# A change to a kernel

A Trainium2 kernel in Tile for eight cores. Each change is traced through the code before it is run; then its result is given, and at the end why.

## The inputs

From the reference program:

~~~python
kernel_name = 'mk_adaln_d1_jaxref_r4_ee8f5a'
_drawn_inputs = setup_float32
def setup_float32(seed: int=0):
    np.random.seed(seed)
    _w = jnp.asarray
    def _L0_attn_setup():
        import jax, jax.numpy as jnp
        import numpy as np
        DIM = 256
        HEADS = 16
        HEAD_DIM = DIM // HEADS
        SCALE = float(HEAD_DIM ** (-0.25))
        ROPE_BASE = 10000.0
        def apply_rope(x):
            B, N, H, D = x.shape
            half = D // 2
            inv_freq = 1.0 / ROPE_BASE ** (jnp.arange(half, dtype=jnp.float32) / half)
            freqs = jnp.arange(N, dtype=jnp.float32)[:, None] * inv_freq[None, :]
            cos = jnp.cos(freqs)[None, :, None, :].astype(x.dtype)
            sin = jnp.sin(freqs)[None, :, None, :].astype(x.dtype)
            x1, x2 = (x[..., :half], x[..., half:])
            return jnp.concatenate([x1 * cos - x2 * sin, x1 * sin + x2 * cos], axis=-1)
        key = jax.random.key(0)
        k1, k2, k3 = jax.random.split(key, 3)
        x = jax.random.normal(k1, (4, 1024, DIM), dtype=jnp.float32)
        w_qkv = jax.random.normal(k2, (DIM, 3 * DIM), dtype=jnp.float32) * 0.02
        w_out = jax.random.normal(k3, (DIM, DIM), dtype=jnp.float32) * 0.02
        return {'x': x, 'w_qkv': w_qkv, 'w_out': w_out}
    _L0_attn_in = _L0_attn_setup()
    def _L0_ffn_setup():
        import jax, jax.numpy as jnp
        import numpy as np
        B, S, D, H, E = (2, 512, 256, 1024, 8)
        key = jax.random.key(0)
        k0, k1, k2, k3 = jax.random.split(key, 4)
        x = jax.random.normal(k0, (B, S, D), dtype=jnp.float32)
        router_w = jax.random.normal(k1, (E, D), dtype=jnp.float32) * 0.02
        w1 = jax.random.normal(k2, (E, D, H), dtype=jnp.float32) * 0.02
        w2 = jax.random.normal(k3, (E, H, D), dtype=jnp.float32) * 0.02
        return {'x': x, 'router_w': router_w, 'w1': w1, 'w2': w2}
    _L0_ffn_in = _L0_ffn_setup()
    _L0_c = _w((lambda *s: np.random.randn(*s).astype(np.float32) * 0.05)(8, 256))
    _L0_wmod = _w((lambda *s: np.random.randn(*s).astype(np.float32) * 0.05)(256, 6 * 256) * 256 ** (-0.5))
    _d = {'L0_attn_x': _L0_attn_in['x'], 'L0_attn_w_qkv': _L0_attn_in['w_qkv'], 'L0_attn_w_out': _L0_attn_in['w_out'], 'L0_ffn_router_w': _L0_ffn_in['router_w'], 'L0_ffn_w1': _L0_ffn_in['w1'], 'L0_ffn_w2': _L0_ffn_in['w2'], 'L0_c': _L0_c, 'L0_wmod': _L0_wmod}
    _x0 = _d['L0_attn_x']
    _d['L0_attn_x'] = jax.random.normal(jax.random.fold_in(jax.random.key(0), 1), (8, 512, 256), dtype=_x0.dtype)
    del _x0
    return _d
def setup_float32(seed=0):
    import zlib
    import numpy as np
    out = dict(_drawn_inputs(seed))
    spreads = {}
    factors = {'L0_attn_w_qkv': 8.0,
     'L0_attn_w_out': 8.0,
     'L0_ffn_router_w': 3.299,
     'L0_ffn_w1': 2.946,
     'L0_ffn_w2': 2.867,
     'L0_c': 2.839,
     'L0_wmod': 2.832}
    for name, (base, spread) in spreads.items():
        noise = np.random.default_rng([zlib.crc32(name.encode()), seed]).standard_normal(out[name].shape)
        drawn = base * np.exp(spread * noise) if base else spread * noise
        out[name] = jnp.asarray(drawn.astype(out[name].dtype))
    for name, factor in factors.items():
        out[name] = (out[name] * factor).astype(out[name].dtype)
    return out
def setup_inputs():
    return {k: jnp.asarray(v).astype(jnp.bfloat16) for k, v in setup_float32(0).items()}
~~~

## The kernel

This version passes the check below. Parts that the changes do not touch are left out, as marked.

~~~python
import contextlib
import numpy as np
import concourse.bass as bass
import concourse.tile as tile
from concourse import mybir
from concourse.kernels.custom_comms.operand import get_peer_info
from concourse.libnrt import PhysicalAddress, logical_to_physical_core_id
F32 = mybir.dt.float32
I32 = mybir.dt.int32
U32 = mybir.dt.uint32
BF16 = mybir.dt.bfloat16
ALU = mybir.AluOpType
ACT = mybir.ActivationFunctionType
AX = mybir.AxisListType
P = 128
NT = 4
H = 16
E = 8
# ... lines 19 to 39 stand in the diff
def _consts():
    import ml_dtypes
    p = np.arange(P)
    cols = {}
    cols["ident"] = np.eye(P)
    cols["tri"] = (p[:, None] <= p[None, :]).astype(np.float32)
    cols["tris"] = (p[:, None] < p[None, :]).astype(np.float32)
    cols["ones"] = np.ones((P, P))
    cols["kident"] = -1000 * np.eye(P)
    cols["iota"] = np.broadcast_to(np.arange(CAP)[None, :], (P, CAP))
    bd = np.zeros((P, 8, 17))
    for h in range(8):
        bd[16 * h : 16 * h + 16, h, :] = 1
    cols["bd"] = bd.reshape(P, 136)
    inv = 1.0 / 10000.0 ** (np.arange(8, dtype=np.float32) / 8)
    fr = np.arange(512, dtype=np.float32)[:, None] * inv[None, :].astype(np.float32)
    co, si = 0.5 * np.cos(fr), 0.5 * np.sin(fr)
# ... lines 57 to 59 left out
    cols = {k: cols[k] for k in ("ident", "ones", "cos", "sin", "bd", "tri", "tris", "kident", "iota")}
# ... lines 61 to 79 left out
    return cb, off, cf, foff
def kernel(tc, ins, outs):
    nc = tc.nc
    x_d = ins["L0_attn_x"][0]
    c_d = ins["L0_c"]
    out_d = outs[0]
    cb_np, off, cf_np, foff = _consts()
    cb_d = nc.inline_tensor(cb_np, name="kconst_b")
# ... lines 88 to 94 stand in the diff
        xv = x_d.rearrange("(i p) d -> p i d", p=P)
        nc.sync.dma_start(out=xb[:, 0:2], in_=xv[:, 0:2])
        ccol = wp.tile([P, 2], BF16, name="ccol")
        nc.scalar.dma_start(out=ccol[:], in_=c_d[0, :].rearrange("(k p) -> p k", p=P))
        cb = wp.tile([P, cb_np.shape[1]], BF16, name="cb")
        nc.gpsimd.dma_start(out=cb[:, 0:256], in_=cb_d[:, 0:256])
        nc.sync.dma_start(out=xb[:, 2:4], in_=xv[:, 2:4])
        wm = fr.tile([P, 2, 1536], BF16, name="wm")
        wmv = ins["L0_wmod"].rearrange("(k p) n -> p k n", p=P)
        nc.sync.dma_start(out=wm[:, :, 0:512], in_=wmv[:, :, 0:512])
        wqkv = fr.tile([P, 2, 768], BF16, name="wqkv")
# ... lines 106 to 109 left out
        cf = wp.tile([P, cf_np.shape[1]], F32, name="cf")
        nc.gpsimd.dma_start(out=cf[:], in_=cf_d[:, :])
        nc.sync.dma_start(out=wm[:, :, 512:1536], in_=wmv[:, :, 512:1536])
        wo = fr.tile([P, 2, 256], BF16, name="wo")
        nc.sync.dma_start(out=wo[:], in_=ins["L0_attn_w_out"].rearrange("(k p) n -> p k n", p=P))
        rw = wp.tile([E, 256], BF16, name="rw")
        nc.sync.dma_start(out=rw[:], in_=ins["L0_ffn_router_w"][:, :])
        w1 = wp.tile([P, E, 2, 1024], BF16, name="w1")
        w2 = wp.tile([P, E, 8, 256], BF16, name="w2")
# ... lines 119 to 126 left out
        qT = fr.tile([P, 2, 512], BF16, name="qT")
        kE = fr.tile([P, 2, 512], BF16, name="kE")
        kO = fr.tile([P, 2, 512], BF16, name="kO")
        hT = fr.tile([P, 2, 512], BF16, name="hT")
        vx = [fr.tile([P, H, 17], BF16, name=f"vx{i}") for i in range(NT)]
        for i in range(NT):
            nc.gpsimd.memset(vx[i][:, :, 16:17], 1.0)
        eps = wp.tile([P, 1], F32, name="eps")
# ... lines 135 to 141 stand in the diff
        wog = fr.tile([P, 2, 256], BF16, name="wog")
        mv1 = fr.tile([P, NT, 2], F32, name="mv1")
        mv2 = fr.tile([P, NT, 2], F32, name="mv2")
        rs1 = fr.tile([P, NT], F32, name="rs1")
        rs2 = fr.tile([P, NT], F32, name="rs2")
        lg = wp.tile([P, NT, E], F32, name="lg")
        mx = wp.tile([P, NT, 8], F32, name="mx")
        m2 = wp.tile([P, NT, 8], F32, name="m2")
        mk = wp.tile([P, NT, E], F32, name="mk")
        sel = wp.tile([P, NT, E], BF16, name="sel")
        pc = wp.tile([P, NT, 2 * E], F32, name="pc")
        pos, cw = pc[:, :, 0:E], pc[:, :, E : 2 * E]
# ... lines 154 to 160 stand in the diff
        Pm = wp.tile([P, NT, E, CAP], BF16, name="Pm")
        tt = {}
# ... lines 163 to 175 stand in the diff
                return fn
            V, A, G, M = nc.vector, nc.scalar, nc.gpsimd, nc.tensor
            sil = wp.tile([P, 2], F32, name="sil")
            silh = wp.tile([P, 2], BF16, name="silh")
            sill = wp.tile([P, 2], F32, name="sill")
            en = wp.tile([P, 2], F32, name="en")
            silR = fr.tile([P, 2, 2, P], BF16, name="silR")
            @op
            def en0():
                A.activation(out=en[:], in_=ccol[:], func=ACT.Exp, scale=-1.0)
            @op
            def si1():
                V.tensor_scalar(en[:], en[:], 1.0, None, ALU.add)
            @op
            def si2():
                V.reciprocal(en[:], en[:])
            @op
            def si3():
                V.tensor_tensor(sil[:], en[:], ccol[:], ALU.mult)
            @op
            def si4():
                V.tensor_copy(silh[:], sil[:])
            @op
            def sl():
                V.tensor_tensor(sill[:], sil[:], silh[:], ALU.subtract)
            @op
            def sr():
# ... lines 203 to 205 left out
            def mod_mm(pair):
                t = pmm.tile([P, 4], F32, name="mc_ps", tag="mm")
                tt["mc", pair] = t
                for vi in range(2):
                    v = (0, 1, 3, 4)[2 * pair + vi]
                    for dh in range(2):
                        for k in range(2):
                            M.matmul(
                                t[:, 2 * vi + dh : 2 * vi + dh + 1],
                                lhsT=wm[:, k, v * 256 + dh * P : v * 256 + dh * P + P],
# ... lines 216 to 219 left out
            def mod_out(pair):
                t = tt["mc", pair]
                V.tensor_scalar(mcol[:, 2 * pair + 1], t[:, 2:4], 1.0, None, ALU.add)
                V.tensor_copy(mcol[:, 2 * pair], t[:, 0:2])
            for pair in range(2):
                ops[f"mc{pair}"] = lambda pair=pair: mod_mm(pair)
                ops[f"mo{pair}"] = lambda pair=pair: mod_out(pair)
            gab = fr.tile([P, 256], F32, name="gab")
            gs = fr.tile([P, 256], F32, name="gs")
            gc = wp.tile([P, 256], F32, name="gc")
            gs1 = wp.tile([P, 256], F32, name="gs1")
            gab1 = wp.tile([P, 256], F32, name="gab1")
            def gate_mm(gi, pool, tag):
# ... lines 233 to 235 left out
                for hl in range(2):
                    for k in range(2):
                        M.matmul(
# ... lines 239 to 246 left out
            def gp():
                gate_mm(0, pmm, "mm")
            @op
            def ga():
                A.activation(out=gab[:], in_=tt["g", 0][:], func=ACT.Abs, scale=2.0)
            @op
            def gsg():
                V.tensor_scalar(gs[:], tt["g", 0][:], 0.0, 0.5, ALU.is_ge, ALU.subtract)
            @op
            def gb():
                V.scalar_tensor_tensor(gB[:, 0], gab[:], 0.5, gs[:], ALU.max, ALU.mult)
            @op
            def gp1():
                gate_mm(1, pS, "S")
            @op
            def gc1():
                A.copy(gc[:], tt["g", 1][:])
                A.activation(out=gab1[:], in_=tt["g", 1][:], func=ACT.Abs, scale=2.0)
            def gate1():
                V.tensor_scalar(gs1[:], gc[:], 0.0, 0.5, ALU.is_ge, ALU.subtract)
                V.scalar_tensor_tensor(gB[:, 1], gab1[:], 0.5, gs1[:], ALU.max, ALU.mult)
            for k in range(2):
                ops[f"wo{k}"] = lambda k=k: G.tensor_tensor(wog[:, k], wo[:, k], gB[:, 0], ALU.mult)
            @op
            def rt():
                t = tt["r", 0] = ptr.tile([P, 2, E], BF16, name="r_ps", tag="tr")
                for k in range(2):
                    M.transpose(t[:, k, :], rw[:, k * P : k * P + P], C("ident")[0:E, 0:E])
            @op
            def rc():
                V.tensor_copy(rwT[:], tt["r", 0][:])
            @op
            def rsc():
                for k in range(2):
                    V.tensor_scalar(rwS[:, k], rwT[:, k], mcol[:, 3, k : k + 1], None, ALU.mult)
            @op
            def rb():
                t = tt["b", 0] = ptr.tile([1, 2, E], F32, name="b_ps", tag="tr")
# ... lines 285 to 291 stand in the diff
                V.tensor_copy(brow[:], tt["b", 0][:])
            @op
            def rb2():
                t = tt["b", 1] = ptr.tile([P, 2, E], F32, name="b2_ps", tag="tr")
                M.matmul(
                    t[:].rearrange("p a b -> p (a b)"),
                    lhsT=onesf[0:1, :],
                    rhs=brow[:].rearrange("p a b -> p (a b)"),
                    start=True,
                    stop=True,
# ... lines 302 to 308 stand in the diff
            def aggr(key, mv, i):
                V.bn_aggr(mv[:, i, :], tt["st" + key, i][:])
            def rstd1(key, mv, i):
                t = T("lnv" + key, [P, 1], F32, ("lnv" + key, i))
                A.activation(out=t[:], in_=mv[:, i, 1:2], func=ACT.Ln, bias=eps[:])
            def rstd2(key, rs, i):
                A.activation(out=rs[:, i : i + 1], in_=tt["lnv" + key, i][:], func=ACT.Exp, scale=-0.5)
            def tile_ops(i):
                tsl = slice(i * P, i * P + P)
                state = {"first": True, "left": 4}
                def zs():
                    stats("1", i, xb[:, i, :])
                def zm():
                    aggr("1", mv1, i)
                def zl():
                    rstd1("1", mv1, i)
                def zr():
                    rstd2("1", rs1, i)
                def z():
                    t = T("z1", [P, 256], BF16, ("z1", i))
                    V.tensor_scalar(t[:], xb[:, i, :], mv1[:, i, 0:1], rs1[:, i : i + 1], ALU.subtract, ALU.mult)
                def tp():
                    t = tt["tp", i] = ptr.tile([P, 2, P], BF16, name="t_ps", tag="tr")
                    for k in range(2):
                        M.transpose(t[:, k, :], tt["z1", i][:, k * P : k * P + P], C("ident"))
                def ha():
                    V.tensor_scalar(
                        hT[:, 0, tsl], tt["tp", i][:, 0, :], mcol[:, 1, 0:1], mcol[:, 0, 0:1], ALU.mult, ALU.add
                    )
                def haa():
                    A.activation(
                        out=hT[:, 0, tsl],
                        in_=tt["tp", i][:, 0, :],
# ... lines 342 to 345 left out
                def hbv():
                    V.tensor_scalar(
                        hT[:, 1, tsl], tt["tp", i][:, 1, :], mcol[:, 1, 1:2], mcol[:, 0, 1:2], ALU.mult, ALU.add
                    )
                def hb():
                    A.activation(
                        out=hT[:, 1, tsl],
                        in_=tt["tp", i][:, 1, :],
# ... lines 354 to 357 left out
                def qk():
                    t = tt["qk", i] = pmm.tile([P, 512], F32, name="qk_ps", tag="mm")
                    for k in range(2):
                        M.matmul(t[:], lhsT=hT[:, k, tsl], rhs=wqkv[:, k, 0:512], start=(k == 0), stop=(k == 1))
                def qkb():
                    t = T("qkb", [P, 32, 2, 8], BF16, ("qkb", i))
                    A.copy(t[:].rearrange("p a b c -> p (a b c)"), tt["qk", i][:])
                def v():
                    t = tt["v", i] = pmm.tile([P, 256], F32, name="v_ps", tag="mm")
                    for k in range(2):
                        M.matmul(t[:], lhsT=hT[:, k, tsl], rhs=wqkv[:, k, 512:768], start=(k == 0), stop=(k == 1))
                def vc():
                    A.copy(vx[i][:, :, 0:16], tt["v", i][:].rearrange("p (h d) -> p h d", d=16))
                def vcv():
                    V.tensor_copy(vx[i][:, :, 0:16], tt["v", i][:].rearrange("p (h d) -> p h d", d=16))
                def t1(V=V):
                    cosb = C("cos")[:, i * 16 : i * 16 + 16].unsqueeze(1).broadcast_to([P, 32, 16])
                    t = T("t1", [P, 32, 16], BF16, ("t1", i))
                    V.tensor_tensor(t[:], tt["qkb", i][:].rearrange("p a b c -> p a (b c)"), cosb, ALU.mult)
                def rot(hf, eng):
                    if ("t2", i) not in tt:
                        T("t2", [P, 32, 2, 8], BF16, ("t2", i))
                    sinb = C("sin")[:, i * 16 + 8 * hf : i * 16 + 8 * hf + 8].unsqueeze(1).broadcast_to([P, 32, 8])
                    eng.tensor_tensor(tt["t2", i][:, :, hf], tt["qkb", i][:, :, 1 - hf], sinb, ALU.mult)
                def ta():
                    rot(0, G)
                def tb():
                    rot(1, G)
                def tva():
                    rot(0, V)
                def tvb():
                    rot(1, V)
                def zz(V=V):
                    a = tt["t1", i][:].rearrange("p a b -> p (a b)")
                    V.tensor_tensor(a, a, tt["t2", i][:].rearrange("p a b c -> p (a b c)"), ALU.add)
                def ex():
                    t = T("ex", [P, 512], BF16, ("ex", i))
                    A.activation(out=t[:], in_=tt["t1", i][:].rearrange("p a b -> p (a b)"), func=ACT.Exp)
                def rl():
                    a = tt["t1", i][:].rearrange("p a b -> p (a b)")
                    V.tensor_scalar(tt["t2", i][:].rearrange("p a b c -> p (a b c)"), a, 0.0, None, ALU.max)
                def rla():
                    a = tt["t1", i][:].rearrange("p a b -> p (a b)")
                    A.activation(out=tt["t2", i][:].rearrange("p a b c -> p (a b c)"), in_=a, func=ACT.Relu)
                def em():
                    V.tensor_scalar(tt["ex", i][:], tt["ex", i][:], 1.0, None, ALU.min)
                def ph(V=V):
                    e = tt["ex", i]
                    V.tensor_tensor(e[:], e[:], tt["t2", i][:].rearrange("p a b c -> p (a b c)"), ALU.add)
                def st():
                    for half in range(2):
                        M.matmul(
                            st_ps[:, half, :],
                            lhsT=tt["ex", i][:, 256 + half * P : 256 + half * P + P],
# ... lines 412 to 414 left out
                            skip_group_check=True,
                        )
                def bd():
                    t = T("bd", [P, 2, 136], BF16, ("bd", i))
                    V.tensor_tensor(t[:], st_ps[:], C("bd").unsqueeze(1).broadcast_to([P, 2, 136]), ALU.mult)
                def kt():
                    t = tt["k", i] = ptr.tile([P, 2, P], BF16, name="k_ps", tag="tr")
                    for k in range(2):
                        M.transpose(t[:, k, :], tt["ex", i][:, 256 + k * P : 256 + k * P + P], C("ident"))
                def qt():
                    t = tt["q", i] = ptr.tile([P, 2, P], BF16, name="q_ps", tag="tr")
                    for k in range(2):
                        M.transpose(t[:, k, :], tt["ex", i][:, k * P : k * P + P], C("ident"))
                def qc():
                    A.copy(qT[:, :, tsl], tt["q", i][:])
                def qcv():
                    V.tensor_copy(qT[:, :, tsl], tt["q", i][:])
                def ke():
                    V.tensor_scalar(kE[:, :, tsl], tt["k", i][:], Fc("me"), None, ALU.mult)
                def ko():
                    V.tensor_scalar(kO[:, :, tsl], tt["k", i][:], Fc("mo"), None, ALU.mult)
                def kea():
                    A.activation(out=kE[:, :, tsl], in_=tt["k", i][:], func=ACT.Copy, scale=Fc("me"))
                def koa():
                    A.activation(out=kO[:, :, tsl], in_=tt["k", i][:], func=ACT.Copy, scale=Fc("mo"))
                def S(h):
                    for j in (2 * h, 2 * h + 1):
                        tt["S", i, j] = pS.tile([P, 4, P], F32, name="S", tag="S")
                    for idx in range(4):
                        half, par = idx // 2, idx % 2
                        for j in (2 * h, 2 * h + 1):
                            M.matmul(
                                tt["S", i, j][:, idx, :],
# ... lines 448 to 452 left out
                def mv_(j):
                    sm = tt["sm", i, j] = fs.tile([P, 4, P], BF16, name="sm", bufs=10)
                    V.tensor_tensor(
                        sm[:], tt["S", i, j][:], C("tri").unsqueeze(1).broadcast_to([P, 4, P]), ALU.mult
                    )
                def ma(j):
                    sm = tt["sm", i, j] = fs.tile([P, 4, P], BF16, name="sm", bufs=10)
                    A.copy(sm[:], tt["S", i, j][:])
                def mg(j):
                    sm = tt["sm", i, j]
                    G.affine_select(
# ... lines 464 to 471 left out
                def vi():
# ... lines 473 to 475 left out
                    for half in range(2):
                        M.matmul(
                            t[:, half * 8 : half * 8 + 8, :].rearrange("p a b -> p (a b)"),
                            lhsT=qT[:, half, tsl],
                            rhs=tt["bd", i - 1][:, half, :],
                            start=(half == 0),
                            stop=False,
                            skip_group_check=True,
                        )
                    state["first"] = False
                def av(j):
                    state["left"] -= 1
                    for idx in range(4):
                        half, par = idx // 2, idx % 2
                        h = half * 8 + 2 * j + par
                        M.matmul(
# ... lines 492 to 496 left out
                            skip_group_check=True,
                        )
                        state["first"] = False
                def dn():
                    t = T("dn", [P, H], F32, ("dn", i))
                    V.tensor_scalar(t[:], tt["o", i][:, :, 16], 1e-6, None, ALU.max)
                def dr():
                    t = tt["dn", i]
                    V.reciprocal(t[:], t[:])
                def ob():
                    o = T("ob", [P, 256], BF16, ("ob", i))
                    V.tensor_tensor(
                        o[:].rearrange("p (h d) -> p h d", d=16),
                        tt["o", i][:, :, 0:16],
                        tt["dn", i][:].unsqueeze(2).broadcast_to([P, H, 16]),
                        ALU.mult,
                    )
                def ot():
                    t = tt["ot", i] = ptr.tile([P, 2, P], BF16, name="ot_ps", tag="tr")
                    for k in range(2):
                        M.transpose(t[:, k, :], tt["ob", i][:, k * P : k * P + P], C("ident"))
                def oc():
                    t = T("oT", [P, 2, P], BF16, ("oT", i))
                    A.copy(t[:], tt["ot", i][:])
                def ocv():
                    t = T("oT", [P, 2, P], BF16, ("oT", i))
                    V.tensor_copy(t[:], tt["ot", i][:])
                def a():
                    t = tt["a", i] = pmm.tile([P, 256], F32, name="a_ps", tag="mm")
                    M.matmul(t[:], lhsT=C("ident"), rhs=xb[:, i, :], start=True, stop=False)
                    for k in range(2):
                        M.matmul(t[:], lhsT=tt["oT", i][:, k, :], rhs=wog[:, k, :], start=False, stop=(k == 1))
                def xc():
                    A.copy(x1[:, i, :], tt["a", i][:])
                def xcv():
                    V.tensor_copy(x1[:, i, :], tt["a", i][:])
                def xs():
                    stats("2", i, tt["a", i][:])
                def xm():
                    aggr("2", mv2, i)
                def xl():
                    rstd1("2", mv2, i)
                def xr():
                    rstd2("2", rs2, i)
# ... lines 541 to 550 stand in the diff
                def z2a():
                    A.activation(
                        out=z2b[:, i], in_=x1[:, i], func=ACT.Identity, scale=rs2[:, i : i + 1], bias=tt["nm", i][:]
                    )
                def zt():
                    t = tt["zt", i] = ptr.tile([P, 2, P], F32, name="zt_ps", tag="tr")
                    for dh in range(2):
                        dsl = slice(dh * P, dh * P + P)
                        M.matmul(t[:, dh], lhsT=xb[:, i, dsl], rhs=C("ident"), start=True, stop=False)
                        for k in range(2):
                            M.matmul(
                                t[:, dh], lhsT=wog[:, k, dsl], rhs=tt["oT", i][:, k, :], start=False, stop=(k == 1)
                            )
                def zc():
                    t = T("zT", [P, 2, P], F32, ("zT", i))
                    A.copy(t[:], tt["zt", i][:])
                def zcv():
                    t = T("zT", [P, 2, P], F32, ("zT", i))
                    V.tensor_copy(t[:], tt["zt", i][:])
                def l():
                    t = tt["l", i] = pmm.tile([P, E], F32, name="l_ps", tag="mm")
                    for k in range(2):
# ... lines 573 to 584 stand in the diff
                    )
                def ty():
                    V.tensor_copy(m2[:, i, 0:2], mx[:, i, 0:2])
                def tm():
                    V.match_replace(mk[:, i], m2[:, i], lg[:, i], 3.0e38)
                def ts():
                    V.tensor_scalar(sel[:, i], mk[:, i], 2.9e38, None, ALU.is_ge)
                def pp():
                    t = tt["pp", i] = pmm.tile([P, E], F32, name="pos_ps", tag="mm")
                    for j in range(i + 1):
                        M.matmul(
                            t[:],
                            lhsT=C("tris") if j == i else C("ones"),
                            rhs=sel[:, j],
                            start=(j == 0),
                            stop=False,
                        )
# ... lines 602 to 615 stand in the diff
                for h in range(2):
                    ops[f"S.{i}.{h}"] = lambda h=h: S(h)
                for j in range(4):
                    for n, fn in (("mv", mv_), ("ma", ma), ("mg", mg), ("av", av)):
# ... lines 620 to 630 stand in the diff
                        mybir.EngineType.PE,
                        mybir.EngineType.DVE,
                        mybir.EngineType.Activation,
                        mybir.EngineType.Pool,
                    }
                )
            )
            for name in ORDER.split():
                ops[name]()
        es.close()
        bp = es.enter_context(tc.sbuf_pool(name="bp", bufs=1, reuse_waits="tile"))
        posB = bp.tile([P, E, 512], BF16, name="posB")
        cwB = bp.tile([P, E, 512], BF16, name="cwB")
        posB2 = bp.tile([P, 4, 512], BF16, name="posB2")
        cwB2 = bp.tile([P, 4, 512], BF16, name="cwB2")
        mine = bp.tile([P, NT, 256], BF16, name="mine")
        every = [bp.tile([P, 7, 256], BF16, name=f"every{i}") for i in range(NT)]
        ysb = bp.tile([P, 12, 256], BF16, name="ysb")
        PT = bp.tile([P, 12, 512], BF16, name="PT")
        ss = wp.tile([P, NT], F32, name="ss")
        pcr = wp.tile([2 * E, 512], BF16, name="pcr")
# ... lines 652 to 681 stand in the diff
                for dh in range(2):
                    if dh == 1 and e == 0:
                        A.activation(
                            out=xe[:, dh],
                            in_=src[dh],
                            func=ACT.Identity,
                            scale=mcol[:, 3, dh : dh + 1],
                            bias=mcol[:, 2, dh : dh + 1],
                        )
                        continue
                    V.tensor_scalar(
                        xe[:, dh], src[dh], mcol[:, 3, dh : dh + 1], mcol[:, 2, dh : dh + 1], ALU.mult, ALU.add
                    )
            def up(e):
                ht = hts[e] = sp.tile([P, 8, CAP], BF16, name="ht", bufs=4)
                for mp in range(4):
                    h_ps = ph.tile([P, 2, CAP], F32, name="h_ps", tag="h_ps")
                    for mm in range(2):
                        m = mp * 2 + mm
                        for k in range(2):
                            M.matmul(
                                h_ps[:, mm],
                                lhsT=w1[:, e, k, m * P : m * P + P],
                                rhs=xes[e][:, k],
# ... lines 706 to 709 left out
            def down(e):
                y_ps = py.tile([P, 256], F32, name="y_ps", tag="y")
                for m in range(8):
                    M.matmul(y_ps[:], lhsT=hts[e][:, m, 0:P], rhs=w2[:, e, m], start=(m == 0), stop=(m == 7))
                V.tensor_tensor(ysb[:, e], y_ps[:], gB[:, 1], ALU.mult)
            def down_pair(g):
                y2_ps = py.tile([P, 256], F32, name="y2_ps", tag="y")
                for m in range(8):
                    for hf in range(2):
                        M.matmul(
                            y2_ps[64 * hf : 64 * hf + 64, :],
                            lhsT=hts[2 * g + hf][:, m, P:CAP],
# ... lines 722 to 725 left out
                V.tensor_tensor(ysb[:, 8 + g], y2_ps[:], gB[:, 1], ALU.mult)
            def place(s, X=V):
# ... lines 728 to 730 left out
                X.tensor_tensor(PT[:, s], eq[:], cbb, ALU.mult)
            def rows():
                t = py.tile([2 * E, 512], F32, name="row_ps", tag="y")
                for i in range(NT):
                    M.transpose(t[:, i * P : i * P + P], pc[:, i], Fc("identf"))
                A.copy(pcr[:], t[:])
                nc.sync.dma_start(out=pcd[:, :], in_=pcr[:])
            def spread():
                for k, (main, pair) in enumerate(((posB, posB2), (cwB, cwB2))):
                    nc.sync.dma_start(
                        out=main[:].rearrange("p e t -> p (e t)"),
                        in_=pcd[k * E : k * E + E, :].flatten().partition_broadcast(P),
                    )
                    pv = pcd[k * E : k * E + E, :].rearrange("(g two) t -> two g t", two=2)
                    for hf in range(2):
                        G.dma_start(out=pair[64 * hf : 64 * hf + 64], in_=pv[hf].partition_broadcast(64))
            cnt = wp.tile([P, E], F32, name="cnt")
            kf = wp.tile([P, E], F32, name="kf")
# ... lines 749 to 755 stand in the diff
                V.tensor_scalar(kf[:], cnt[:], float(CAP), None, ALU.is_gt)
                V.scalar_tensor_tensor(kf[:], cnt[:], float(CAP + P), kf[:], ALU.is_gt, ALU.add)
                V.scalar_tensor_tensor(kf[:], cnt[:], float(CAP + 2 * P), kf[:], ALU.is_gt, ALU.add)
                V.tensor_reduce(ks[:], kf[:], AX.X, ALU.add)
                V.tensor_copy(ki[:], ks[:])
            def overflow():
                trips = nc.values_load(ki[0:1, 0:1], min_val=0, max_val=24)
                with tc.If(trips > 0):
                    left = ov.tile([P, E], F32, name="left")
                    V.tensor_scalar(left[:], cnt[:], float(CAP), None, ALU.subtract)
                    posx = ov.tile([P, NT, E], F32, name="posx")
                    V.tensor_scalar(posx[:], pos, float(CAP), None, ALU.subtract)
# ... lines 768 to 774 left out
                    yo = ov.tile([P, 256], BF16, name="yo")
                    with tc.For_i(0, trips):
                        V.max(top[:], left[:])
                        V.max_index(idx[:], top[:], left[:])
                        e = nc.values_load(idx[0:1, 0:1], min_val=0, max_val=E - 1)
                        one = bass.ds(e, 1)
                        for i in range(NT):
                            V.tensor_scalar(G1[:, i], C("iota")[:, 0:P], posx[:, i, one], None, ALU.is_equal)
# ... lines 783 to 789 stand in the diff
                                    t[:, dh],
                                    lhsT=z2b[:, i, dh * P : dh * P + P],
                                    rhs=G1[:, i],
                                    start=(i == 0),
                                    stop=(i == NT - 1),
                                )
                        for dh in range(2):
                            V.tensor_scalar(
# ... lines 798 to 804 stand in the diff
                                    M.matmul(
                                        t[:, mm],
                                        lhsT=w1[:, one, k, m * P : m * P + P].rearrange("p a b -> p (a b)"),
                                        rhs=xo[:, k],
                                        start=(k == 0),
# ... lines 810 to 816 stand in the diff
                                lhsT=ho[:, m],
                                rhs=w2[:, one, m].rearrange("p a b -> p (a b)"),
                                start=(m == 0),
# ... lines 820 to 831 stand in the diff
                                    lhsT=GT[:, (2 * h + i) * P : (2 * h + i + 1) * P],
                                    rhs=yo[:],
                                    start=True,
                                    stop=True,
                                )
                            V.tensor_tensor(x1[:, 2 * h : 2 * h + 2], x1[:, 2 * h : 2 * h + 2], t[:], ALU.add)
# ... lines 838 to 844 stand in the diff
            up(0)
            V.tensor_tensor(cw, el[:], sel[:], ALU.mult)
            affine(1)
            V.tensor_reduce(ss[:], cw, AX.X, ALU.add)
            V.scalar_tensor_tensor(ss[:], zsum[:], 1e-9, ss[:], ALU.mult, ALU.add)
            V.reciprocal(ss[:], ss[:])
            V.tensor_tensor(cw, cw, ss[:].unsqueeze(2).broadcast_to([P, NT, E]), ALU.mult)
            build_p(2)
            up(1)
            gather(2)
# ... lines 855 to 859 left out
            for ev in every:
                G.memset(ev[:], 0.0)
            for s in (8, 1, 9, 10, 11):
                place(s, G)
            places = ([], [], [], [0, 2], [3], [4, 5], [6, 7], [])
            for e in range(E):
                down(e)
                if e + 3 < E:
                    gather(e + 3)
# ... lines 869 to 880 left out
                    overflow()
            for i in range(NT):
                acc = ph.tile([P, 256], F32, name="acc", tag="h_ps")
                slots = [0, 1, 2, 3, 4, 5, 6, 8, 9, 10, 7, 11]
                for s in slots:
                    M.matmul(
                        acc[:], lhsT=PT[:, s, i * P : i * P + P], rhs=ysb[:, s], start=(s == 0), stop=(s == 11)
# ... lines 888 to 893 stand in the diff
                first = arm.logical - rank
                pas = [
                    PhysicalAddress.from_phys(
                        logical_to_physical_core_id(first + r, arm.node_id_4, trn_type="TRN2"), node_id=arm.node_id_4
                    )
                    for r in range(8)
                ]
# ... lines 901 to 920 left out
        es.close()
~~~

## The check

Each version is built for the chip and then run in the instruction-level simulator with its race detector on. The run must end, and the outputs must be finite and agree with the reference within bounds. A version can fail by a data race, a semaphore race, a deadlock, NaN or inf, wrong values, a read of memory that it has not written, or a refusal by the build. The simulator fills memory that was never written with NaN and refuses most reads of bytes that still belong to an earlier tile. Tile gives a tile its slot at its first write; tiles of one tag take their slots in the order in which the code first writes them, while other ready work may be reordered; a deadlock over slots is found when the kernel is built.

## Change 1, to the kernel above

~~~diff
--- before.py
+++ after.py
@@ -19,21 +19,21 @@
 CAP = 192
 MESH = ("core_a", "core_b", "hbm")
 ORDER = """
-en0 si1 zs.0 si2 zm.0 si3 zl.0 si4 zs.2 zr.0 zm.2 z.0 mc0 zl.2 zs.3 tp.0 zr.2 mo0 zm.3 ha.0 zl.3 z.2 zr.3
-zs.1 hb.0 tp.2 zm.1 z.3 qk.0 zl.1 ha.2 hbv.2 zr.1 tp.3 z.1 qkb.0 qk.2 hbv.3 ha.3 ta.0 t1.0 tp.1 qk.3 qkb.2
-ha.1 sl tvb.0 hb.1 v.0 ta.2 tvb.2 zz.0 qkb.3 qk.1 vcv.0 ex.0 t1.2 t1g.3 v.3 tvb.3 qkb.1 em.0 v.2 rl.0 vc.3
-rt tvb.1 v.1 t1g.1 vc.2 tva.1 sr mc1 rc ph.0 mo1 kt.0 rsc st.0 zzg.2 qt.0 zz.1 koa.0 gp qcv.0 kea.0 rl.1
-bd.0 ex.1 ta.3 S.0.0 gsg ex.2 rb em.1 zzg.3 ph.1 ma.0.0 em.2 ma.0.1 kt.1 rr rl.2 qt.1 ke.1 mg.0.0 vc.1 S.0.1
-qcv.1 ex.3 ko.1 st.1 phg.2 vi.0 mv.0.2 av.0.0 ma.0.3 vi.1 rb2 ga em.3 rla.3 S.1.1 bd.1 mg.0.3 kt.2 rbc
-mv.1.3 ma.1.2 st.2 qt.2 mg.0.1 av.0.3 kea.2 av.0.2 ph.3 mg.1.2 S.1.0 qc.2 gb koa.2 av.1.3 av.0.1 mv.1.1
-ma.1.0 wo1 av.1.2 qt.3 kt.3 dn.0 qc.3 mg.1.0 S.2.0 dr.0 kea.3 ob.0 av.1.1 vi.2 ma.2.0 mv.2.1 wo0 av.1.0 ot.0
-koa.3 dn.1 mg.2.0 S.2.1 dr.1 oc.0 ob.1 av.2.1 a.0 ma.2.2 mv.2.3 ot.1 av.2.0 xs.0 mg.2.2 S.3.0 oc.1 xm.0
-av.2.3 xcv.0 zt.1 ma.3.1 mv.3.0 av.2.2 xl.0 zt.0 mg.3.1 xr.0 dn.2 dr.2 nm.0 S.3.1 ob.2 zc.0 a.1 c2.0 zcv.1
-ma.3.2 bd.2 l.0 ma.3.3 xs.1 mg.3.2 z2a.0 xcv.1 ot.2 mg.3.3 vi.3 lb.0 xm.1 av.3.0 oc.2 tx.0 av.3.1 ty.0 xl.1
-av.3.2 tm.0 av.3.3 ng.0 xr.1 a.2 ts.0 el.0 dn.3 nm.1 dr.3 pp.0 zt.2 ob.3 xc.2 ps.0 ot.3 xs.2 zc.2 l.1 oc.3
-xm.2 z2.1 xl.2 c2.1 pm.0.0 a.3 xr.2 lb.1 nm.2 tx.1 zt.3 z2a.2 xs.3 l.2 ng.1 ty.1 xm.3 zc.3 tm.1 xcv.3 xl.3
-ts.1 c2.2 xr.3 l.3 w w el.1 lb.2 nm.3 tx.2 z2a.3 ng.2 ty.2 c2.3 pp.1 w w w w tm.2 el.2 gp1 lb.3 ts.2 tx.3
-ps.1 ty.3 pp.2 w w w w w w tm.3 ng.3 gc1 ts.3 ps.2 pm.1.0 pp.3 pm.2.0 el.3 ps.3 pm.3.0
+en0 si1 zs.1 zs.0 zs.2 zm.0 zm.2 si2 zl.2 si3 si4 zm.1 zr.2 sl mc0 zl.1 z.2 zr.1 mo0 zl.0 tp.2 z.1 zr.0 sr
+hbv.2 tp.1 ha.2 hbv.1 qk.2 ha.1 z.0 zs.3 tp.0 qkb.2 qk.1 zm.3 ha.0 zl.3 tvb.2 ta.2 mc1 zr.3 t1.2 hb.0 v.1
+z.3 qkb.1 rt mo1 tp.3 zz.2 vc.1 qk.0 tb.1 hbv.3 ex.2 tva.1 ha.3 t1g.1 v.0 rl.2 qkb.0 em.2 qk.3 rc ph.2 vc.0
+t1.0 tb.0 kt.2 qkb.3 zz.1 qt.2 v.3 kea.2 ta.0 qcv.2 gp t1.3 ex.1 tvb.3 ta.3 zz.0 v.2 koa.2 em.1 ex.0 rl.1
+zzg.3 S.2.1 ph.1 ma.2.2 rl.0 kt.1 em.0 qt.1 rsc ma.2.3 mg.2.2 ke.1 qc.1 rl.3 S.2.0 ko.1 ga mg.2.3 ph.0 vc.2
+rb ma.2.0 mv.2.1 kt.0 vc.3 st.0 rr mg.2.0 gsg kea.0 S.1.1 bd.0 koa.0 rb2 mv.1.3 ma.1.2 st.1 qt.0 ex.3 vi.1
+bd.1 mg.1.2 S.1.0 gb qc.0 vi.2 em.3 av.2.0 ma.1.0 wo0 vi.0 av.2.2 ph.3 av.2.3 ma.1.1 av.2.1 rbc av.1.2 rsx
+mg.1.0 av.1.3 dn.2 qt.3 dr.2 S.0.0 ob.2 qc.3 mg.1.1 av.1.0 mv.0.1 ma.0.0 ot.2 wo1 kt.3 av.1.1 st.2 ocv.2
+koa.3 S.0.1 mg.0.0 dn.1 kea.3 dr.1 av.0.1 ob.1 zt.2 ma.0.3 mv.0.2 ot.1 a.2 zc.2 mg.0.3 bd.2 oc.1 S.3.1 xs.2
+av.0.3 av.0.0 mv.3.2 ma.3.3 av.0.2 zt.1 xc.2 dn.0 mg.3.3 S.3.0 dr.0 xm.2 ob.0 a.1 xl.2 ma.3.1 mv.3.0 ot.0
+xr.2 vi.3 xs.1 av.3.2 mg.3.1 oc.0 av.3.0 av.3.3 xm.1 a.0 zcv.1 xl.1 xcv.1 av.3.1 xr.1 zt.0 xs.0 z2g.1 dn.3
+xm.0 l.1 xc.0 dr.3 ob.3 zc.0 xl.0 z2.2 ot.3 xr.0 l.0 lb.1 z2g.0 oc.3 tx.1 ty.1 tm.1 a.3 ts.1 ng.1 lb.0 el.1
+tx.0 zt.3 xs.3 ng.0 el.0 l.2 xm.3 zcv.3 xl.3 ty.0 xr.3 tm.0 xc.3 l.3 ts.0 lb.2 z2g.3 tx.2 ty.2 tm.2 pp.0
+pp.1 w w w w gp1 lb.3 ps.1 ng.2 tx.3 ts.2 pmg.1.0 ty.3 el.2 ps.0 pp.2 w w w w w ga.0 tm.3 gc1 ts.3 ps.2 ng.3
+pp.3 ga.1 ga.2 pm.2.0 pmg.0.0 el.3 ps.3 pm.3.0
 """
 def input_shard_spec():
     return {"L0_attn_x": (MESH, None, None), "L0_c": (MESH, None)}
@@ -88,7 +88,7 @@
     cf_d = nc.inline_tensor(cf_np, name="kconst_f")
     pcd = nc.dram_tensor("pcd", [2 * E, 512], BF16)
     with tc.sbuf_pool(name="w", bufs=1) as wp, tc.sbuf_pool(name="s", bufs=2) as sp:
-        es, es2 = contextlib.ExitStack(), contextlib.ExitStack()
+        es, es2, es3 = contextlib.ExitStack(), contextlib.ExitStack(), contextlib.ExitStack()
         fr = es.enter_context(tc.sbuf_pool(name="fr", bufs=1))
         fs = es.enter_context(tc.sbuf_pool(name="fs", bufs=2))
         xb = fr.tile([P, NT, 256], BF16, name="xb")
@@ -135,7 +135,9 @@
         nc.vector.memset(eps[:], 1e-5)
         x1 = wp.tile([P, NT, 256], F32, name="x1")
         z2b = wp.tile([P, NT, 256], BF16, name="z2b")
-        onesf = fr.tile([P, P], F32, name="onesf")
+        mean_w = fr.tile([P, 1], F32, name="mean_w")
+        nc.gpsimd.memset(mean_w[:], 1.0 / 256)
+        onesf = fr.tile([1, P], F32, name="onesf")
         nc.gpsimd.memset(onesf[:], 1.0)
         mcol = wp.tile([P, 4, 2], F32, name="mcol")
         gB = wp.tile([P, 2, 256], F32, name="gB")
@@ -154,7 +156,7 @@
         nc.vector.memset(m2[:], -3.0e38)
         rwT = wp.tile([P, 2, E], F32, name="rwT")
         rwS = wp.tile([P, 2, E], F32, name="rwS")
-        rbias = wp.tile([P, 2, E], F32, name="rbias")
+        rbias = wp.tile([P, E], F32, name="rbias")
         neg = wp.tile([P, NT], F32, name="neg")
         el = wp.tile([P, NT, E], F32, name="el")
         zsum = wp.tile([P, NT], F32, name="zsum")
@@ -163,13 +165,31 @@
         def T(name, shape, dt, key):
             tt[key] = fr.tile(shape, dt, name=name + "_" + str(key[1]))
             return tt[key]
+        ptr = es3.enter_context(tc.psum_pool(name="ptr", bufs=2, reuse_waits="tile"))
+        pst = es3.enter_context(tc.psum_pool(name="pst", bufs=1, reuse_waits="tile"))
+        xes = {}
+        def gather(e, tiles=range(NT)):
+            if e not in xes:
+                t = ptr.tile([P, 2, CAP], F32, name="xe_ps", tag="tr")
+                xes[e] = [t[:, 0], t[:, 1]]
+                if e == 0:
+                    u = pst.tile([P, CAP], F32, name="xe0_ps", tag="x")
+                    xes[e][1] = u[:]
+            for i in tiles:
+                for dh in range(2):
+                    nc.tensor.matmul(
+                        xes[e][dh],
+                        lhsT=z2b[:, i, dh * P : dh * P + P],
+                        rhs=Pm[:, i, e],
+                        start=(i == 0 and (dh == 0 or e == 0)),
+                        stop=(i == NT - 1),
+                        skip_group_check=True,
+                    )
         with (
             tc.psum_pool(name="pmm", bufs=3) as pmm,
-            tc.psum_pool(name="ptr", bufs=2) as ptr,
             tc.psum_pool(name="pS", bufs=2) as pS,
-            tc.psum_pool(name="pst", bufs=1) as pst,
         ):
-            st_ps = pst.tile([P, 2, 136], F32, name="st_ps")
+            st_ps = pst.tile([P, 2, 136], F32, name="st_ps", tag="x")
             ops = {}
             def op(fn):
                 ops[fn.__name__] = fn
@@ -285,7 +305,7 @@
                 for k in range(2):
                     M.matmul(t[:, 0], lhsT=mcol[:, 2, k : k + 1], rhs=rwT[:, k], start=(k == 0), stop=(k == 1))
                 for k in range(2):
-                    M.matmul(t[:, 1], lhsT=onesf[:, 0:1], rhs=rwS[:, k], start=(k == 0), stop=(k == 1))
+                    M.matmul(t[:, 1], lhsT=mean_w[:], rhs=rwS[:, k], start=(k == 0), stop=(k == 1))
             brow = fr.tile([1, 2, E], F32, name="brow")
             @op
             def rr():
@@ -302,7 +322,10 @@
                 )
             @op
             def rbc():
-                V.tensor_copy(rbias[:], tt["b", 1][:])
+                V.tensor_copy(rbias[:], tt["b", 1][:, 0])
+            @op
+            def rsx():
+                V.tensor_tensor(rwS[:], rwS[:], tt["b", 1][:, 1:2].broadcast_to([P, 2, E]), ALU.subtract)
             def stats(key, i, src):
                 t = T("bst" + key, [P, 6], F32, ("st" + key, i))
                 V.bn_stats(t[:], src)
@@ -541,10 +564,7 @@
                 def nm():
                     t = T("nm", [P, 1], F32, ("nm", i))
                     V.tensor_scalar(t[:], mv2[:, i, 0:1], rs2[:, i : i + 1], -1.0, ALU.mult, ALU.mult)
-                def c2():
-                    t = T("c2", [P, E], F32, ("c2", i))
-                    V.scalar_tensor_tensor(t[:], rbias[:, 1], tt["nm", i][:], rbias[:, 0], ALU.mult, ALU.add)
-                def z2():
+                def z2(V=V):
                     V.tensor_scalar(
                         z2b[:, i], x1[:, i], mv2[:, i, 0:1], rs2[:, i : i + 1], ALU.subtract, ALU.mult
                     )
@@ -573,12 +593,12 @@
                         M.matmul(t[:], lhsT=tt["zT", i][:, k], rhs=rwS[:, k], start=(k == 0), stop=(k == 1))
                 def lb():
                     V.scalar_tensor_tensor(
-                        lg[:, i], tt["l", i][:], rs2[:, i : i + 1], tt["c2", i][:], ALU.mult, ALU.add
+                        lg[:, i], tt["l", i][:], rs2[:, i : i + 1], rbias[:], ALU.mult, ALU.add
                     )
                 def tx():
                     V.max(mx[:, i], lg[:, i])
                 def ng():
-                    V.tensor_scalar(neg[:, i : i + 1], mx[:, i, 0:1], -1.0, None, ALU.mult)
+                    G.tensor_scalar(neg[:, i : i + 1], mx[:, i, 0:1], -1.0, None, ALU.mult)
                 def el_():
                     A.activation(
                         out=el[:, i], in_=lg[:, i], func=ACT.Exp, bias=neg[:, i : i + 1], accum_out=zsum[:, i : i + 1]
@@ -602,14 +622,14 @@
                     M.matmul(t[:], lhsT=C("kident"), rhs=sel[:, i], start=False, stop=True)
                 def ps():
                     V.tensor_scalar(pos[:, i], tt["pp", i][:], 1000.0, None, ALU.add)
-                def pm(e):
+                def pm(e, V=V):
                     V.tensor_scalar(Pm[:, i, e, :], C("iota"), pos[:, i, e : e + 1], None, ALU.is_equal)
                 one = dict(
                     zs=zs, zm=zm, zl=zl, zr=zr, z=z, tp=tp, ha=ha, haa=haa, hb=hb, hbv=hbv, qk=qk, qkb=qkb, v=v, vc=vc, vcv=vcv, rla=rla, ocv=ocv, zcv=zcv,
                     t1=t1, ta=ta, tb=tb, tva=tva, tvb=tvb, zz=zz, ex=ex, rl=rl, em=em, ph=ph, st=st, bd=bd, kt=kt, qt=qt,
                     qc=qc, qcv=qcv, ke=ke, kea=kea, ko=ko, koa=koa, vi=vi, dn=dn, dr=dr, ob=ob, ot=ot, oc=oc, a=a, xc=xc, xcv=xcv,
-                    xs=xs, xm=xm, xl=xl, xr=xr, z2=z2, nm=nm, c2=c2, zt=zt, zc=zc, l=l, lb=lb, tx=tx, ty=ty, tm=tm, ts=ts,
-                    pp=pp, ps=ps, z2a=z2a, t1g=lambda: t1(G), zzg=lambda: zz(G), phg=lambda: ph(G), ng=ng, el=el_,
+                    xs=xs, xm=xm, xl=xl, xr=xr, z2=z2, nm=nm, zt=zt, zc=zc, l=l, lb=lb, tx=tx, ty=ty, tm=tm, ts=ts,
+                    pp=pp, ps=ps, z2a=z2a, z2g=lambda: z2(G), t1g=lambda: t1(G), zzg=lambda: zz(G), phg=lambda: ph(G), ng=ng, el=el_,
                 )
                 for n, fn in one.items():
                     ops[f"{n}.{i}"] = fn
@@ -620,11 +640,14 @@
                         ops[f"{n}.{i}.{j}"] = lambda fn=fn, j=j: fn(j)
                 for e in range(2):
                     ops[f"pm.{i}.{e}"] = lambda e=e: pm(e)
+                    ops[f"pmg.{i}.{e}"] = lambda e=e: pm(e, G)
             for i in range(NT):
                 tile_ops(i)
             def wm_():
                 M.matmul(st_ps[:, 0, 0:P], lhsT=C("ident"), rhs=C("ones"), start=True, stop=True)
             ops["w"] = wm_
+            for i in range(NT - 1):
+                ops[f"ga.{i}"] = lambda i=i: gather(0, [i])
             es2.enter_context(
                 tc.manual_schedule(
                     engines={
@@ -652,30 +675,12 @@
         with (
             tc.psum_pool(name="py", bufs=2, reuse_waits="tile") as py,
             tc.psum_pool(name="ph", bufs=3, reuse_waits="tile") as ph,
-            tc.psum_pool(name="pg", bufs=2, reuse_waits="tile") as pg,
-            tc.psum_pool(name="px", bufs=1, reuse_waits="tile") as px,
             tc.sbuf_pool(name="ov", bufs=1, reuse_waits="tile") as ov,
         ):
-            xes, hts = {}, {}
+            hts = {}
             def build_p(e):
                 for i in range(NT):
                     V.tensor_scalar(Pm[:, i, e, :], C("iota"), pos[:, i, e : e + 1], None, ALU.is_equal)
-            def gather(e):
-                t = pg.tile([P, 2, CAP], F32, name="xe_ps")
-                xes[e] = [t[:, 0], t[:, 1]]
-                if e == 0:
-                    u = px.tile([P, CAP], F32, name="xe0_ps", tag="x")
-                    xes[e][1] = u[:]
-                for i in range(NT):
-                    for dh in range(2):
-                        M.matmul(
-                            xes[e][dh],
-                            lhsT=z2b[:, i, dh * P : dh * P + P],
-                            rhs=Pm[:, i, e],
-                            start=(i == 0 and (dh == 0 or e == 0)),
-                            stop=(i == NT - 1),
-                            skip_group_check=True,
-                        )
             def affine(e):
                 src = xes[e]
                 xe = xes[e] = sp.tile([P, 2, CAP], BF16, name="xe", bufs=3)
@@ -749,7 +754,7 @@
             ks = wp.tile([P, 1], F32, name="ks")
             ki = wp.tile([P, 1], I32, name="ki")
             def count_overflow():
-                t = px.tile([P, E], F32, name="cnt_ps", tag="x")
+                t = pst.tile([P, E], F32, name="cnt_ps", tag="x")
                 for i in range(NT):
                     M.matmul(t[:], lhsT=C("ones"), rhs=sel[:, i], start=(i == 0), stop=(i == NT - 1))
                 V.tensor_copy(cnt[:], t[:])
@@ -783,7 +788,7 @@
                             V.tensor_scalar(
                                 G2[:, i], C("iota")[:, 0:P], posx[:, i, one], cw[:, i, one], ALU.is_equal, ALU.mult
                             )
-                        t = px.tile([P, 2, P], F32, name="xo_ps", tag="x")
+                        t = pst.tile([P, 2, P], F32, name="xo_ps", tag="x")
                         for dh in range(2):
                             for i in range(NT):
                                 M.matmul(
@@ -798,7 +803,7 @@
                                 xo[:, dh], t[:, dh], mcol[:, 3, dh : dh + 1], mcol[:, 2, dh : dh + 1], ALU.mult, ALU.add
                             )
                         for mp in range(4):
-                            t = px.tile([P, 2, P], F32, name="ho_ps", tag="x")
+                            t = pst.tile([P, 2, P], F32, name="ho_ps", tag="x")
                             for mm in range(2):
                                 m = mp * 2 + mm
                                 for k in range(2):
@@ -810,7 +815,7 @@
                                         stop=(k == 1),
                                     )
                             A.activation(out=ho[:, 2 * mp : 2 * mp + 2], in_=t[:], func=ACT.Gelu)
-                        t = px.tile([P, 256], F32, name="yo_ps", tag="x")
+                        t = pst.tile([P, 256], F32, name="yo_ps", tag="x")
                         for m in range(8):
                             M.matmul(
                                 t[:],
@@ -820,12 +825,12 @@
                                 stop=(m == 7),
                             )
                         V.tensor_tensor(yo[:], t[:], gB[:, 1], ALU.mult)
-                        t = px.tile([P, 512], F32, name="gt_ps", tag="x")
+                        t = pst.tile([P, 512], F32, name="gt_ps", tag="x")
                         for i in range(NT):
                             M.transpose(t[:, i * P : i * P + P], G2[:, i], Fc("identf"))
                         V.tensor_copy(GT[:], t[:])
                         for h in range(2):
-                            t = px.tile([P, 2, 256], F32, name="ao_ps", tag="x")
+                            t = pst.tile([P, 2, 256], F32, name="ao_ps", tag="x")
                             for i in range(2):
                                 M.matmul(
                                     t[:, i],
@@ -838,7 +843,7 @@
                         V.tensor_scalar(posx[:, :, one], posx[:, :, one], float(P), None, ALU.subtract)
                         V.tensor_scalar(left[:, one], left[:, one], float(P), None, ALU.subtract)
             A.preload_act_table_set("gelu_and_others")
-            gather(0)
+            gather(0, [NT - 1])
             build_p(1)
             affine(0)
             gather(1)
@@ -888,6 +893,7 @@
                     )
                 V.tensor_tensor(mine[:, i], acc[:], x1[:, i], ALU.add)
         es2.close()
+        es3.close()
         with tc.collective(replica_groups=[list(range(8))], shared_outs=[ev[:] for ev in every], sems=NT) as cc:
             for arm in tc.SwitchCoreId(engines=[mybir.EngineType.Pool]):
                 rank = arm.logical % 8
~~~

### Trace

1. Hunks in order.
   - `ORDER` is replaced. It gains, among others, `rsx`, `z2g`, `pmg.0.0`, `pmg.1.0` and `ga.0`, `ga.1`, `ga.2`, and drops, among others, `nm` and `c2`.
   - `es3` is added.
   - `mean_w` [P,1] is added and `onesf` shrinks to [1,P].
   - `rbias` shrinks to [P,E].
   - `ptr` and `pst` move into `es3`, opened before `pmm` and `pS`. `gather` moves up and takes `tiles`; its PSUM tiles use `ptr` tag "tr" and `pst` tag "x". `st_ps` gets tag "x".
   - `rb` uses `mean_w`; `rbc` copies half 0; `rsx` subtracts half 1 from `rwS`.
   - `c2` is removed; `z2`, `pm` take an engine; `lb` adds `rbias[:]`; `ng` moves to `G`.
   - `ops` gains `pmg` and `ga.{i}` for i in 0..2.
   - `pg` and `px` are gone; overflow tiles use `pst`. The tail calls `gather(0, [NT - 1])`. `es3.close()` follows `es2.close()`.

2. Router algebra. Before, the logit was `l*rs2 + nm*sum(rwS) + bias`, with nm = -mean*rs2. Now `rb` forms sum(rwS)/256, `rb2` spreads it over 128 partitions through `onesf[0:1, :]`, and `rsx` makes rwS minus that mean. The product with x1 is x·rwS - sum(x)*sum(rwS)/256 = x·rwS - mean(x)*sum(rwS). The two forms agree. `lb` multiplies by rs2 and adds half 0. No slip here.

3. Is `rwS` used in the right state? The order is `rsc`, `rb`, `rr`, `rb2`, `rbc`, `rsx`, and the first `l` is `l.1`, well after. `rb` reads the unreduced `rwS`, and `l.1` reads the reduced one. `rsx` has one PSUM input (`tt["b", 1]`) and one SBUF input, which VectorE may take. `mean_w` and `onesf` are both memset before use; the matmul reads only `onesf[0:1, :]`, inside the new shape.

4. New GpSimd operands. `ng` reads `mx` and writes `neg`, both SBUF. `z2g` reads `x1`, `mv2`, `rs2` and writes `z2b`, all SBUF. `pmg` reads the iota constant and `pos` (in `pc`) and writes `Pm`, all SBUF. The Trainium skill's PSUM page bars GpSimd only from PSUM, so these stand. Order: `tx.1` precedes `ng.1`, which precedes `el.1`; `tx.2`, `ng.2`, `el.2` and `tx.3`, `ng.3`, `el.3` hold too. `xcv.1 ... xr.1 ... z2g.1`, `xc.0 ... xr.0 ... z2g.0` and `xc.3 ... z2g.3` also hold.

5. PSUM space. First phase: ptr 2, pst 1, pmm 3, pS 2 = 8 banks. Second phase: ptr 2, pst 1, py 2, ph 3 = 8 banks. `xe_ps` is 2*192*4 = 1536 bytes and fits one bank. `st_ps` is 2*136*4 = 1088 bytes and also fits. The space closes exactly at 8.

6. Does the single "x" slot deadlock? `st_ps` is accessed by `st`, `bd` and `w`. The last `w` stands immediately before `ga.0` ("w w w w w ga.0"), `bd.2` is far earlier, and there is no later `st`. So `xe0_ps` can take the slot in `ga.0` after `st_ps` is released. The "tr" tag: the last earlier user is `zt.3`, read by `zcv.3` before `ga.0`, so a slot is free. `gather(1)` takes the second and `gather(2)` waits for `affine(0)` to release the first, as printed. In the middle, `b2_ps` is held from `rb2` to `rsx`, and the only "tr" allocation in between is `qt.0`, with `kt.0` already drained by `kea.0 koa.0`. Two slots are enough.

7. State matmuls. `st.0 ... bd.0 ... st.1 ... vi.1 bd.1 ... vi.2 ... st.2 ... bd.2 ... vi.3`: each snapshot is taken between the sums and before its reader. `vi.0` precedes `av.0.1`; `wo0` and `wo1` precede `a.2`.

8. Accumulation of the early gather. For i=0 both halves start: the flag is `i == 0 and (dh == 0 or e == 0)` with e=0. Tiles 1 and 2 add, and tile 3 stops in `gather(0, [NT - 1])`. The two halves lie in different banks, so neither start clears the other's bits.

9. Now the operands of the early gather. It reads `z2b[:, i, ...]` and `Pm[:, i, e]`, so `ga.i` needs both before it.
   - i=0: `z2g.0` comes before `ga.0`. Who writes `Pm[:, 0, 0]`? The only writers are `pm.0.0` or `pmg.0.0` (`build_p` is called in the printed lines for 1 and 2). `pm.0.0` occurs nowhere in the new `ORDER`. `pmg.0.0` occurs once, in the last line: "pp.3 ga.1 ga.2 pm.2.0 pmg.0.0 el.3 ps.3 pm.3.0". `ga.0` stands one line above: "w w w w w ga.0 tm.3 gc1".
   - i=1: `pmg.1.0` stands before `ga.0` and before `ga.1`. Good.
   - i=2: `ga.2` stands directly before `pm.2.0`, so it reads `Pm[:, 2, 0]` before its writer.
   - i=3: `pm.3.0` ends the order, and `gather(0, [NT - 1])` follows. Good.

10. Could something reorder these? The order is executed by `for name in ORDER.split(): ops[name]()`, so the matmuls of `ga.0` are traced before the `pmg.0.0` instruction. Dependencies come from access history in traced order: `ga.0` finds no earlier write of `Pm[:, 0, 0]`, and `pmg.0.0` becomes a write after read that waits for the matmul. No schedule can put the write first.

11. What do the bytes hold? `Pm` is in `wp` with bufs=1 and gets its slot at its first write, `pmg.1.0`, which covers only `[:, 1, 0]`. The ranges `[:, 0, 0]` and `[:, 2, 0]` are unwritten at that point, and no printed memset covers them. `wp` is the first pool opened and stays open, so they held no earlier tile either. The PE streams never-written memory as its moving operand, 192 columns for each of two halves, in `ga.0`; `ga.2` does the same. Any NaN would go on into `xe_ps` and expert 0.

12. Remaining places. Overflow tiles on `pst` "x" keep the bufs=1 pattern that `px` had. `es3.close()` comes after all printed PSUM use. `es.close()` closes SBUF pools while the PSUM pools of `es3` stay open; the Trainium skill does not say whether pool closing must nest across memories, and this stays a small doubt.

13. Weighing. The router algebra, bank count, slots and accumulation flags close. The fault in steps 9 to 11 is certain on every schedule: `ga.0` consumes `Pm[:, 0, 0]` before `pmg.0.0` writes it, and `ga.2` does the same against `pm.2.0`. The forecast is a failure by reading never-written memory, with NaN in expert 0 as the consequence if the read itself were let through.

Verdict before the run: it reads memory that it has not written, or goes out of bounds (chance of passing: 4 in 100).

### Result

The version read memory that it had not written, or went out of bounds.

~~~text
concourse.bass_interp.WorkerFailure: Worker process crashed during simulation: 1 (exit code 1), 2 (exit code 1), 3 (exit code 1), 4 (exit code 1), 5 (exit code 1), 6 (exit code 1), 7 (exit code 1), 8 (exit code 1)
Worker 1 raised RuntimeError: Attempt to read data for sbuf tensor Pm_185 (id: 48) accessed memory that's uninitialized
(The other workers' errors are in this exception's `raised`, and on stderr.)
~~~

## Why change 1 failed

Another version passed the same check. Against the failing version (the hunks that bear on the fault; 2 others are left out):

~~~diff
--- before.py
+++ after.py
@@ -19,21 +19,21 @@
 CAP = 192
 MESH = ("core_a", "core_b", "hbm")
 ORDER = """
-en0 si1 zs.1 zs.0 zs.2 zm.0 zm.2 si2 zl.2 si3 si4 zm.1 zr.2 sl mc0 zl.1 z.2 zr.1 mo0 zl.0 tp.2 z.1 zr.0 sr
-hbv.2 tp.1 ha.2 hbv.1 qk.2 ha.1 z.0 zs.3 tp.0 qkb.2 qk.1 zm.3 ha.0 zl.3 tvb.2 ta.2 mc1 zr.3 t1.2 hb.0 v.1
-z.3 qkb.1 rt mo1 tp.3 zz.2 vc.1 qk.0 tb.1 hbv.3 ex.2 tva.1 ha.3 t1g.1 v.0 rl.2 qkb.0 em.2 qk.3 rc ph.2 vc.0
-t1.0 tb.0 kt.2 qkb.3 zz.1 qt.2 v.3 kea.2 ta.0 qcv.2 gp t1.3 ex.1 tvb.3 ta.3 zz.0 v.2 koa.2 em.1 ex.0 rl.1
-zzg.3 S.2.1 ph.1 ma.2.2 rl.0 kt.1 em.0 qt.1 rsc ma.2.3 mg.2.2 ke.1 qc.1 rl.3 S.2.0 ko.1 ga mg.2.3 ph.0 vc.2
-rb ma.2.0 mv.2.1 kt.0 vc.3 st.0 rr mg.2.0 gsg kea.0 S.1.1 bd.0 koa.0 rb2 mv.1.3 ma.1.2 st.1 qt.0 ex.3 vi.1
-bd.1 mg.1.2 S.1.0 gb qc.0 vi.2 em.3 av.2.0 ma.1.0 wo0 vi.0 av.2.2 ph.3 av.2.3 ma.1.1 av.2.1 rbc av.1.2 rsx
-mg.1.0 av.1.3 dn.2 qt.3 dr.2 S.0.0 ob.2 qc.3 mg.1.1 av.1.0 mv.0.1 ma.0.0 ot.2 wo1 kt.3 av.1.1 st.2 ocv.2
-koa.3 S.0.1 mg.0.0 dn.1 kea.3 dr.1 av.0.1 ob.1 zt.2 ma.0.3 mv.0.2 ot.1 a.2 zc.2 mg.0.3 bd.2 oc.1 S.3.1 xs.2
-av.0.3 av.0.0 mv.3.2 ma.3.3 av.0.2 zt.1 xc.2 dn.0 mg.3.3 S.3.0 dr.0 xm.2 ob.0 a.1 xl.2 ma.3.1 mv.3.0 ot.0
-xr.2 vi.3 xs.1 av.3.2 mg.3.1 oc.0 av.3.0 av.3.3 xm.1 a.0 zcv.1 xl.1 xcv.1 av.3.1 xr.1 zt.0 xs.0 z2g.1 dn.3
-xm.0 l.1 xc.0 dr.3 ob.3 zc.0 xl.0 z2.2 ot.3 xr.0 l.0 lb.1 z2g.0 oc.3 tx.1 ty.1 tm.1 a.3 ts.1 ng.1 lb.0 el.1
-tx.0 zt.3 xs.3 ng.0 el.0 l.2 xm.3 zcv.3 xl.3 ty.0 xr.3 tm.0 xc.3 l.3 ts.0 lb.2 z2g.3 tx.2 ty.2 tm.2 pp.0
-pp.1 w w w w gp1 lb.3 ps.1 ng.2 tx.3 ts.2 pmg.1.0 ty.3 el.2 ps.0 pp.2 w w w w w ga.0 tm.3 gc1 ts.3 ps.2 ng.3
-pp.3 ga.1 ga.2 pm.2.0 pmg.0.0 el.3 ps.3 pm.3.0
+en0 si1 zs.1 si2 si3 zm.1 zs.2 zl.1 si4 zm.2 zr.1 zs.0 mc0 zl.2 z.1 zr.2 mo0 tp.1 zm.0 z.2 zl.0 hbv.1 tp.2
+ha.1 zr.0 z.0 hb.2 qk.1 zs.3 haa.2 zm.3 sl tp.0 qk.2 qkb.1 hbv.0 ha.0 zl.3 v.1 tb.1 t1.1 zr.3 qkb.2 qk.0
+tva.1 vcv.1 sr zzg.1 tvb.2 mc1 t1.2 v.0 z.3 rt mo1 ta.2 qkb.0 tp.3 rc rl.1 rsc haa.3 t1.0 gp tb.0 hb.3 tva.0
+ex.1 zzg.2 qk.3 gsg vc.0 em.1 rb ga ph.1 qkb.3 zzg.0 v.3 rl.2 rr ex.2 qt.1 gb kt.1 qcv.1 v.2 kea.1 em.2 ta.3
+rb2 rl.0 koa.1 ph.2 vc.3 tb.3 vcv.2 S.1.1 ex.0 rsx rbc qt.2 t1g.3 mv.1.2 ma.1.3 kt.2 qc.2 em.0 kea.2 S.1.0
+ph.0 koa.2 zzg.3 mv.1.0 kt.0 ma.1.1 st.0 qt.0 kea.0 bd.0 S.2.0 mg.1.3 rl.3 ex.3 st.1 vi.1 mv.2.0 wo0 av.1.0
+ma.2.1 av.1.3 av.1.2 em.3 qc.0 mg.1.1 bd.1 S.2.1 koa.0 ph.3 vi.2 mg.2.1 mv.2.3 ma.2.2 av.1.1 qt.3 av.2.0 wo1
+kt.3 qc.3 dn.1 S.0.0 dr.1 kea.3 ob.1 mg.2.2 av.2.3 av.2.1 ma.0.1 mv.0.0 st.2 vi.0 ot.1 koa.3 av.2.2 bd.2
+mg.0.1 S.0.1 oc.1 dn.2 av.0.0 dr.2 a.1 mv.0.2 ma.0.3 av.0.1 zt.1 xs.1 mg.0.3 ob.2 av.0.2 xc.1 S.3.0 xm.1
+zc.1 ot.2 av.0.3 mv.3.1 ma.3.0 l.1 xl.1 dn.0 oc.2 mg.3.0 dr.0 xr.1 S.3.1 ob.0 z2g.1 zt.2 lb.1 ma.3.3 tx.1
+mv.3.2 a.2 zc.2 ng.1 mg.3.3 ty.1 el.1 ot.0 tm.1 vi.3 xs.2 av.3.1 oc.0 av.3.2 av.3.3 xm.2 xc.2 ts.1 av.3.0
+zt.0 xl.2 dn.3 xr.2 dr.3 a.0 ob.3 z2g.2 zc.0 ot.3 xs.0 l.0 ocv.3 xm.0 xcv.0 xl.0 a.3 xr.0 zt.3 lb.0 z2g.0
+xs.3 l.2 xm.3 zc.3 tx.0 ty.0 xl.3 ng.0 tm.0 el.0 ts.0 l.3 lb.2 xr.3 xc.3 tx.2 ty.2 ng.2 z2g.3 tm.2 pp.1 pp.0
+gp1 el.2 lb.3 ps.1 tx.3 ps.0 ts.2 ty.3 pm.0.0 ng.3 pp.2 pmg.1.0 tm.3 gc1 ga.0 ts.3 ps.2 pm.2.0 pp.3 el.3
+ga.1 ps.3 pm.3.0 ga.2 ga.3
 """
 def input_shard_spec():
     return {"L0_attn_x": (MESH, None, None), "L0_c": (MESH, None)}
~~~

The message names `Pm_185` as read while uninitialized. The gather streams `rhs=Pm[:, i, e]`. In the failing `ORDER`, `ga.0` ("w w w w w ga.0 tm.3 gc1") stands before the only writer of `Pm[:, 0, 0]`, `pmg.0.0`, in "pp.3 ga.1 ga.2 pm.2.0 pmg.0.0". `ga.2` likewise stands before `pm.2.0`, the only writer of `Pm[:, 2, 0]`. `ops[name]()` runs the names in that order, so both writes are recorded as following the reads, and Tile protects the reads from the writes, not the reverse. The message does not say which slice; likely `ga.0`, the first such read.

The deciding rule: the code issues the operations in `ORDER`, and Tile takes the dependencies from that order. The passing `ORDER` has `pm.0.0` and `pmg.1.0` before `ga.0`, `pm.2.0` before `ga.1` and `ga.2`, and `pm.3.0` before `ga.3`. All four slices are written before they are read: a cure, not a silenced check.

In the kernel before the change, `gather(0)` ran whole, after all of `ORDER`, whose `pm.0.0` to `pm.3.0` had been issued. A chip would be harmed too (not run): the matmul would multiply whatever the SBUF bytes held and put it into expert 0's rows.

The trace in hindsight. Steps 9 to 11 decided it: they listed the writer of each `Pm[:, i, 0]` and found `ga.0` ahead of `pmg.0.0` and `ga.2` ahead of `pm.2.0`, and the message names `Pm`. Step 7 on `vi` and `av` rested partly on left-out lines, and the absence of another `Pm` writer in step 11 rests on printed lines, borne out by the message. Step 12's doubt, closing the SBUF pools of `es` while the PSUM pools of `es3` stay open, is settled for the build: the failing version has that arrangement and was built, since its error comes from the simulation.

To carry over. When a hand-written order gains an early, per-tile consumer that used to run after the whole list, find for every slice it reads the one entry that writes it, and check that entry stands earlier in the list.
